# A change to a kernel

A Trainium2 kernel in Tile for eight cores. Each change is traced through the code before it is run; then its result is given, and at the end why.

## The inputs

From the reference program:

~~~python
kernel_name = 'mk_macaron_d1_jaxref_r8_fc5962'
_drawn_inputs = setup_float32
def setup_float32(seed: int=0):
    np.random.seed(seed)
    _w = jnp.asarray
    def _L0_attn_setup():
        import jax, jax.numpy as jnp
        import numpy as np
        B, S, D, H = (2, 256, 128, 16)
        HD = D // H
        MAX_BIAS = 8.0
        def _alibi_bias(T, Sk, dtype):
            slopes = (2.0 ** (-MAX_BIAS / H)) ** jnp.arange(1, H + 1, dtype=dtype)
            qpos = jnp.arange(T)[:, None]
            kpos = jnp.arange(Sk)[None, :]
            rel = -jnp.abs(kpos - qpos).astype(dtype)
            return slopes[:, None, None] * rel[None]
        key = jax.random.key(0)
        ks = jax.random.split(key, 5)
        sc = 1.0 / np.sqrt(D)
        return {'x': jax.random.normal(ks[0], (B, S, D), jnp.float32), 'Wq': jax.random.normal(ks[1], (D, D), jnp.float32) * sc, 'bq': jnp.zeros((D,), jnp.float32), 'Wk': jax.random.normal(ks[2], (D, D), jnp.float32) * sc, 'bk': jnp.zeros((D,), jnp.float32), 'Wv': jax.random.normal(ks[3], (D, D), jnp.float32) * sc, 'bv': jnp.zeros((D,), jnp.float32), 'Wo': jax.random.normal(ks[4], (D, D), jnp.float32) * sc, 'bo': jnp.zeros((D,), jnp.float32)}
    _L0_attn_in = _L0_attn_setup()
    def _L0_ffn_setup():
        import jax, jax.numpy as jnp
        import numpy as np
        B, T, D, E, TOP_K = (4, 512, 128, 8, 2)
        CAPACITY_FACTOR = 1.5
        key = jax.random.key(0)
        k1, k2, k3 = jax.random.split(key, 3)
        x = jax.random.normal(k1, (B, T, D), dtype=jnp.float32)
        Wr = jax.random.normal(k2, (E, D), dtype=jnp.float32) * 0.02
        We = jax.random.normal(k3, (E, D, D), dtype=jnp.float32) * 0.02
        return {'x': x, 'Wr': Wr, 'We': We}
    _L0_ffn_in = _L0_ffn_setup()
    _d = {'L0_attn_x': _L0_attn_in['x'], 'L0_attn_Wq': _L0_attn_in['Wq'], 'L0_attn_bq': _L0_attn_in['bq'], 'L0_attn_Wk': _L0_attn_in['Wk'], 'L0_attn_bk': _L0_attn_in['bk'], 'L0_attn_Wv': _L0_attn_in['Wv'], 'L0_attn_bv': _L0_attn_in['bv'], 'L0_attn_Wo': _L0_attn_in['Wo'], 'L0_attn_bo': _L0_attn_in['bo'], 'L0_ffn_Wr': _L0_ffn_in['Wr'], 'L0_ffn_We': _L0_ffn_in['We']}
    _x0 = _d['L0_attn_x']
    _d['L0_attn_x'] = jax.random.normal(jax.random.fold_in(jax.random.key(0), 1), (16, 512, 128), dtype=_x0.dtype)
    del _x0
    return _d
def setup_float32(seed=0):
    import zlib
    import numpy as np
    out = dict(_drawn_inputs(seed))
    spreads = {'L0_attn_bq': (0.0, 0.333),
     'L0_attn_bk': (0.0, 0.8),
     'L0_attn_bv': (0.0, 0.1),
     'L0_attn_bo': (0.0, 0.1)}
    factors = {}
    for name, (base, spread) in spreads.items():
        noise = np.random.default_rng([zlib.crc32(name.encode()), seed]).standard_normal(out[name].shape)
        drawn = base * np.exp(spread * noise) if base else spread * noise
        out[name] = jnp.asarray(drawn.astype(out[name].dtype))
    for name, factor in factors.items():
        out[name] = (out[name] * factor).astype(out[name].dtype)
    return out
def setup_inputs():
    return {k: jnp.asarray(v).astype(jnp.bfloat16) for k, v in setup_float32(0).items()}
~~~

## The kernel

This version passes the check below.

~~~python
import ml_dtypes
import numpy as np
import concourse.bass as bass
from concourse import mybir
F32 = mybir.dt.float32
BF16 = mybir.dt.bfloat16
ALU = mybir.AluOpType
ACTF = mybir.ActivationFunctionType
P = 128
NT = 4
NB = 2
E = 8
H = 16
HD = 8
CAP = 193.0
EPS = 1e-5
def input_shard_spec():
    return {"L0_attn_x": (("core_a", "core_b", "hbm"), None, None)}
def _consts():
    ident = np.eye(P, dtype=np.float32)
    tri = np.triu(np.ones((P, P), np.float32), 1)
    ones = np.ones((P, P), np.float32)
    cb = np.concatenate([ident, tri, ones], axis=1).astype(ml_dtypes.bfloat16)
    slopes = (2.0 ** (-8.0 / H)) ** np.arange(1, H + 1, dtype=np.float64)
    kl = np.arange(P, dtype=np.float64)[:, None, None]
    dl = np.arange(NT, dtype=np.float64)[None, :, None]
    w = np.exp(slopes[None, None, :] * (kl - 64 - 128 * dl))
    w[w < 1.2e-38] = 0.0
    winv = np.exp(-slopes[None, :] * (np.arange(P, dtype=np.float64)[:, None] - 64))
    qmask = (np.arange(P)[:, None] % 32 // HD == np.arange(4)[None, :])
    cf = np.concatenate([w.reshape(P, NT * H), winv, qmask], axis=1).astype(np.float32)
    return cb, cf
def bcast(ap, dim, n):
    shape = list(ap.shape)
    ap = ap.unsqueeze(dim)
    return ap.to_broadcast(shape[:dim] + [n] + shape[dim:])
def kernel(tc, ins, outs):
    nc = tc.nc
    x_in = ins["L0_attn_x"]
    out = outs[0]
    cb_np, cf_np = _consts()
    cb_d = nc.inline_tensor(cb_np, name="cb_d")
    cf_d = nc.inline_tensor(cf_np, name="cf_d")
    with (
        tc.sbuf_pool(name="const", bufs=1) as cp,
        tc.sbuf_pool(name="keep", bufs=1) as kp,
        tc.sbuf_pool(name="work", bufs=3) as wk,
        tc.sbuf_pool(name="pt", bufs=6) as ptp,
        tc.psum_pool(name="ps_s", bufs=2) as ps_s,
        tc.psum_pool(name="ps_av", bufs=1) as ps_av,
        tc.psum_pool(name="ps_m", bufs=3) as ps_m,
    ):
        x_sb = [kp.tile([P, NB, P], BF16, name=f"x{i}") for i in range(NT)]
        xv = x_in[:, :, :].rearrange("b (i p) d -> i p b d", p=P)
        cb = cp.tile([P, 3 * P], BF16, name="cb")
        cf = cp.tile([P, NT * H + H + 4], F32, name="cf")
        wr = cp.tile([P, E], BF16, name="wr")
        we = cp.tile([P, E, P], BF16, name="we")
        wq = cp.tile([P, P], BF16, name="wq")
        wk_ = cp.tile([P, P], BF16, name="wk_")
        wv = cp.tile([P, P], BF16, name="wv")
        wo = cp.tile([P, P], BF16, name="wo")
        bq = cp.tile([P, 1], BF16, name="bq")
        bv = cp.tile([P, 1], BF16, name="bv")
        bo = cp.tile([P, P], BF16, name="bo")
        nc.sync.dma_start(x_sb[0][:], xv[0])
        nc.scalar.dma_start(cb[:], cb_d[:, :])
        nc.gpsimd.dma_start(we[:], ins["L0_ffn_We"][:, :, :].rearrange("e d f -> d e f"))
        nc.sync.dma_start(wr[:], ins["L0_ffn_Wr"][:, :].rearrange("e d -> d e"))
        nc.scalar.dma_start(cf[:], cf_d[:, :])
        nc.sync.dma_start(x_sb[1][:], xv[1])
        nc.sync.dma_start(wq[:], ins["L0_attn_Wq"][:, :])
        nc.scalar.dma_start(wk_[:], ins["L0_attn_Wk"][:, :])
        nc.sync.dma_start(wv[:], ins["L0_attn_Wv"][:, :])
        nc.sync.dma_start(bq[:], ins["L0_attn_bq"][:].unsqueeze(1))
        nc.sync.dma_start(x_sb[2][:], xv[2])
        nc.sync.dma_start(x_sb[3][:], xv[3])
        nc.sync.dma_start(wo[:], ins["L0_attn_Wo"][:, :])
        nc.sync.dma_start(bv[:], ins["L0_attn_bv"][:].unsqueeze(1))
        nc.sync.dma_start(bo[:], ins["L0_attn_bo"][:].unsqueeze(0).to_broadcast([P, P]))
        ident = cb[:, 0:P]
        tri = cb[:, P : 2 * P]
        ones = cb[:, 2 * P : 3 * P]
        wtab = cf[:, 0 : NT * H].rearrange("p (t h) -> p t h", h=H)
        winv = cf[:, NT * H : NT * H + H]
        qmask = cf[:, NT * H + H :]
        mhalf = cp.tile([P, NB], F32, name="mhalf")
        nc.gpsimd.memset(mhalf[:], -0.5)
        bqf = cp.tile([P, 1], F32, name="bqf")
        nc.gpsimd.tensor_copy(bqf[:], bq[:])
        bvb = cp.tile([P, P], BF16, name="bvb")
        nc.gpsimd.tensor_copy(bvb[:], bv[:].to_broadcast([P, P]))
        vp = [
            [kp.tile([P, NT - j, H, 10], BF16, name=f"vp{b}_{j}") for j in range(NT)]
            for b in range(NB)
        ]
        for j in range(NT):
            for b in range(NB):
                nc.gpsimd.memset(vp[b][j][:, :, :, 9:10], 1.0)
                nc.gpsimd.tensor_copy(
                    vp[b][j][:, :, :, 8:9], wtab[:, 0 : NT - j, :].unsqueeze(3)
                )
        bo_bc = cp.tile([P, P], F32, name="bo_bc")
        kt = [kp.tile([P, NB, P], BF16, name=f"kt{i}") for i in range(NT)]
        qm = [[kp.tile([P, 4, P], BF16, name=f"qm{b}_{i}") for i in range(NT)] for b in range(NB)]
        x1b = [kp.tile([P, NB, P], F32, name=f"x1b{i}") for i in range(NT)]
        x2 = [kp.tile([P, NB, P], F32, name=f"x2_{i}") for i in range(NT)]
        mine = kp.tile([P, NT, NB, P], BF16, name="mine")
        sels = {}
        def layernorm_T(xin, tagp):
            st = wk.tile([P, NB, 6], F32, name="st")
            mv = wk.tile([P, NB, 2], F32, name="mv")
            for b in range(NB):
                nc.vector.bn_stats(st[:, b, :], xin[:, b, :])
            for b in range(NB):
                nc.vector.bn_aggr(mv[:, b, :], st[:, b, :])
            rs = wk.tile([P, NB], F32, name="rs")
            nc.gpsimd.tensor_scalar(rs[:], mv[:, :, 1], EPS, None, ALU.add)
            nc.gpsimd.tensor_tensor(rs[:], rs[:], mhalf[:], ALU.pow)
            xn = wk.tile([P, NB, P], BF16, name="xn")
            for b in range(NB):
                nc.vector.tensor_scalar(
                    xn[:, b, :], xin[:, b, :], mv[:, b, 0:1], rs[:, b : b + 1],
                    ALU.subtract, ALU.mult,
                )
            tp = ps_m.tile([P, NB, P], BF16, name="tp", tag="m")
            for b in range(NB):
                nc.tensor.transpose(tp[:, b, :], xn[:, b, :], ident)
            xt = wk.tile([P, NB, P], BF16, name="xt" + tagp)
            nc.vector.tensor_copy(xt[:], tp[:])
            return xt
        def moe(key, i, xin, xout):
            xt = layernorm_T(xin, "m")
            lg = ps_m.tile([P, NB, E], F32, name="lg", tag="m")
            for b in range(NB):
                nc.tensor.matmul(lg[:, b, :], xt[:, b, :], wr[:], start=True, stop=True)
            m8 = wk.tile([P, NB, 8], F32, name="m8")
            for b in range(NB):
                nc.vector.max(m8[:, b, :], lg[:, b, :])
            sel = kp.tile([P, NB, E], BF16, name=f"sel{key}{i}")
            sels[key, i] = sel
            nc.vector.tensor_tensor(
                sel[:], lg[:], m8[:, :, 1:2].to_broadcast([P, NB, E]), ALU.is_ge
            )
            dl = wk.tile([P, NB, E], F32, name="dl")
            nc.vector.tensor_tensor(
                dl[:], lg[:], m8[:, :, 0:1].to_broadcast([P, NB, E]), ALU.subtract
            )
            pos = ps_m.tile([P, NB, E], F32, name="pos", tag="m")
            for j in range(i + 1):
                nc.tensor.matmul(
                    pos[:], tri if j == i else ones, sels[key, j][:],
                    start=(j == 0), stop=(j == i),
                )
            ex = wk.tile([P, NB, E], F32, name="ex")
            nc.scalar.activation(ex[:], dl[:], ACTF.Exp)
            es = wk.tile([P, NB, E], F32, name="es")
            nc.vector.tensor_tensor(es[:], ex[:], sel[:], ALU.mult)
            den = wk.tile([P, NB], F32, name="den")
            nc.vector.tensor_reduce(den[:], es[:], axis=mybir.AxisListType.X, op=ALU.add)
            rd = wk.tile([P, NB], F32, name="rd")
            nc.vector.reciprocal(rd[:], den[:])
            gk = wk.tile([P, NB, E], F32, name="gk")
            nc.vector.scalar_tensor_tensor(gk[:], pos[:], CAP, es[:], ALU.is_lt, ALU.mult)
            g = wk.tile([P, NB, E], F32, name="g")
            nc.vector.scalar_tensor_tensor(
                g[:], gk[:], 0.5, rd[:].unsqueeze(2).to_broadcast([P, NB, E]),
                ALU.mult, ALU.mult,
            )
            yg = wk.tile([P, E, NB, P], BF16, name="yg")
            for b in range(NB):
                for hf in range(2):
                    y = ps_m.tile([P, 4, P], F32, name="y", tag="m")
                    nc.tensor.matmul(
                        y[:], xt[:, b, :], we[:, 4 * hf : 4 * hf + 4, :], start=True, stop=True
                    )
                    nc.vector.tensor_tensor(
                        yg[:, 4 * hf : 4 * hf + 4, b, :], y[:],
                        g[:, b, 4 * hf : 4 * hf + 4].unsqueeze(2).to_broadcast([P, 4, P]),
                        ALU.mult,
                    )
            mo = ps_m.tile([P, NB, P], F32, name="mo", tag="m")
            for e in range(E):
                nc.tensor.matmul(
                    mo[:], ident, yg[:, e, :, :], start=(e == 0), stop=(e == E - 1)
                )
            nc.vector.tensor_tensor(xout, xin[:], mo[:], ALU.add)
        def qkv(i, x1):
            xt = layernorm_T(x1, "a")
            nc.gpsimd.tensor_tensor(
                x1b[i][:], x1[:], bo_bc[:].unsqueeze(1).to_broadcast([P, NB, P]), ALU.add
            )
            qk = ps_m.tile([P, 2, NB, P], F32, name="qk", tag="m")
            nc.tensor.matmul(qk[:, 0], wq[:], xt[:], start=True, stop=True)
            nc.tensor.matmul(qk[:, 1], wk_[:], xt[:], start=True, stop=True)
            nc.vector.tensor_copy(kt[i][:], qk[:, 1])
            for b in range(NB):
                nc.vector.scalar_tensor_tensor(
                    qm[b][i][:], qk[:, 0, b, :].unsqueeze(1).to_broadcast([P, 4, P]),
                    bqf[:], qmask.unsqueeze(2).to_broadcast([P, 4, P]), ALU.add, ALU.mult,
                )
            v = ps_m.tile([P, NB, P], F32, name="v", tag="m")
            for b in range(NB):
                nc.tensor.matmul(v[:, b, :], xt[:, b, :], wv[:], start=True, stop=True)
            for b in range(NB):
                nd = NT - i
                vb = v[:, b, :].rearrange("p (h d) -> p h d", d=HD)
                nc.vector.tensor_tensor(
                    vp[b][i][:, :, :, 0:8],
                    vb.unsqueeze(1).to_broadcast([P, nd, H, HD]),
                    wtab[:, 0:nd, :].unsqueeze(3).to_broadcast([P, nd, H, HD]),
                    ALU.mult,
                )
        def attn(i, b):
            av = ps_av.tile([P, H, 10], F32, name="av")
            n = 0
            for j in range(i + 1):
                for hf in range(2):
                    s = ps_s.tile([P, 2, 4, P], F32, name="s")
                    for g2 in range(2):
                        r = 32 * (2 * hf + g2)
                        nc.tensor.matmul(
                            s[:, g2], kt[j][r : r + 32, b, :], qm[b][i][r : r + 32, :, :],
                            start=True, stop=True,
                        )
                    pt = ptp.tile([P, 8, P], BF16, name="pt")
                    nc.scalar.activation(
                        pt[:], s[:].rearrange("p a c q -> p (a c) q"), ACTF.Exp,
                        scale=float(HD) ** -0.5,
                    )
                    if j == i:
                        nc.gpsimd.affine_select(
                            out=pt[:], in_=pt[:], pattern=[[0, 8], [1, P]],
                            compare_op=ALU.is_ge, fill=0.0, base=0, channel_multiplier=-1,
                        )
                    for hh in range(8):
                        h = 8 * hf + hh
                        nc.tensor.matmul(
                            av[:, h, :], pt[:, hh, :], vp[b][j][:, i - j, h, :],
                            start=(n == 0), stop=(n == 16 * (i + 1) - 1),
                            skip_group_check=True,
                        )
                        n += 1
            rc = wk.tile([P, H], F32, name="rc")
            nc.vector.reciprocal(rc[:], av[:, :, 8])
            o = wk.tile([P, H, HD], BF16, name="o")
            nc.vector.tensor_tensor(
                o[:], av[:, :, 0:8], rc[:].unsqueeze(2).to_broadcast([P, H, HD]), ALU.mult
            )
            ot_ps = ps_m.tile([P, P], BF16, name="ot_ps", tag="m")
            nc.tensor.transpose(ot_ps[:], o[:].rearrange("p h d -> p (h d)"), ident)
            ot = wk.tile([P, P], BF16, name="ot")
            nc.vector.tensor_copy(ot[:], ot_ps[:])
            wo_ps = ps_m.tile([P, P], F32, name="wo_ps", tag="m")
            nc.tensor.matmul(wo_ps[:], ot[:], wo[:], start=True, stop=True)
            nc.vector.tensor_tensor(x2[i][:, b, :], x1b[i][:, b, :], wo_ps[:], ALU.add)
        x1 = [kp.tile([P, NB, P], F32, name=f"x1_{i}") for i in range(NT)]
        moe("a", 0, x_sb[0], x1[0][:])
        bop = ps_m.tile([P, P], F32, name="bop", tag="m")
        nc.tensor.matmul(bop[:], bvb[:], wo[:], start=True, stop=True)
        nc.vector.tensor_tensor(bo_bc[:], bop[:], bo[:], ALU.add)
        qkv(0, x1[0])
        for i in range(NT):
            for b in range(NB):
                attn(i, b)
            if i + 1 < NT:
                moe("a", i + 1, x_sb[i + 1], x1[i + 1][:])
                qkv(i + 1, x1[i + 1])
            moe("b", i, x2[i], mine[:, i])
        every = kp.tile([P, 8, NT * NB * P], BF16, name="every")
        with tc.collective(
            replica_groups=[list(range(8))], shared_outs=[every[:]], sems=1
        ) as cc:
            (recv,) = cc.sems
            cc.remote_dma_broadcast_einops(
                every[:], mine[:].rearrange("p i b d -> p (i b d)"),
                remote_sem=recv, repeat="R p f -> S p R f",
            )
            cc.wait_inc(recv, 16, acquire=[every[:]])
        ov = out[:, :, :].rearrange("(r b) (i p) d -> r p i b d", b=NB, p=P)
        engs = [nc.sync, nc.scalar]
        for r in range(8):
            ev = every[:, r, :].rearrange("p (i b d) -> p i b d", b=NB, d=P)
            for b in range(NB):
                engs[(r + b) % 2].dma_start(out=ov[r, :, :, b], in_=ev[:, :, b])
~~~

## The check

Each version is built for the chip and then run in the instruction-level simulator with its race detector on. The run must end, and the outputs must be finite and agree with the reference within bounds. A version can fail by a data race, a semaphore race, a deadlock, NaN or inf, wrong values, a read of memory that it has not written, or a refusal by the build. The simulator fills memory that was never written with NaN and refuses most reads of bytes that still belong to an earlier tile. Tile gives a tile its slot at its first write; tiles of one tag take their slots in the order in which the code first writes them, while other ready work may be reordered; a deadlock over slots is found when the kernel is built. The race detector takes semaphore waits and drains, with what follows from them, as order. Queue order serves between TensorE's matmuls and transposes, except in the row-tile case below; on another engine it does not order a compute instruction's write after an earlier compute instruction's read, whatever the distance. It also counts as data races, when nothing orders them, two engines on one PSUM bank and 32-partition quadrant, reads included; two matmuls from different row tiles of one tiling mode into one bank and quadrant; and two Pool instructions in which different Q7 cores both read or both write the same 16 partitions, the cores being counted from each operand's start partition. A wait on an engine's compute instruction covers its earlier compute instructions. Most reads of SBUF or PSUM bytes last written under another tensor's name are refused, padding included.

## Change 1, to the kernel above

~~~diff
--- before.py
+++ after.py
@@ -87,9 +87,7 @@
         mhalf = cp.tile([P, NB], F32, name="mhalf")
         nc.gpsimd.memset(mhalf[:], -0.5)
         bqf = cp.tile([P, 1], F32, name="bqf")
-        nc.gpsimd.tensor_copy(bqf[:], bq[:])
         bvb = cp.tile([P, P], BF16, name="bvb")
-        nc.gpsimd.tensor_copy(bvb[:], bv[:].to_broadcast([P, P]))
         vp = [
             [kp.tile([P, NT - j, H, 10], BF16, name=f"vp{b}_{j}") for j in range(NT)]
             for b in range(NB)
@@ -97,40 +95,47 @@
         for j in range(NT):
             for b in range(NB):
                 nc.gpsimd.memset(vp[b][j][:, :, :, 9:10], 1.0)
-                nc.gpsimd.tensor_copy(
-                    vp[b][j][:, :, :, 8:9], wtab[:, 0 : NT - j, :].unsqueeze(3)
-                )
         bo_bc = cp.tile([P, P], F32, name="bo_bc")
         kt = [kp.tile([P, NB, P], BF16, name=f"kt{i}") for i in range(NT)]
         qm = [[kp.tile([P, 4, P], BF16, name=f"qm{b}_{i}") for i in range(NT)] for b in range(NB)]
         x1b = [kp.tile([P, NB, P], F32, name=f"x1b{i}") for i in range(NT)]
-        x2 = [kp.tile([P, NB, P], F32, name=f"x2_{i}") for i in range(NT)]
+        x2 = [kp.tile([P, NB, P], BF16, name=f"x2_{i}") for i in range(NT)]
         mine = kp.tile([P, NT, NB, P], BF16, name="mine")
         sels = {}
-        def layernorm_T(xin, tagp):
+        def setup_late():
+            nc.gpsimd.tensor_copy(bvb[:], bv[:].to_broadcast([P, P]))
+            bop = ps_m.tile([P, P], F32, name="bop", tag="m")
+            nc.tensor.matmul(bop[:], bvb[:], wo[:], start=True, stop=True)
+            nc.vector.tensor_tensor(bo_bc[:], bop[:], bo[:], ALU.add)
+        def stats(xin):
             st = wk.tile([P, NB, 6], F32, name="st")
             mv = wk.tile([P, NB, 2], F32, name="mv")
             for b in range(NB):
                 nc.vector.bn_stats(st[:, b, :], xin[:, b, :])
-            for b in range(NB):
                 nc.vector.bn_aggr(mv[:, b, :], st[:, b, :])
+            ve = wk.tile([P, NB], F32, name="ve")
             rs = wk.tile([P, NB], F32, name="rs")
-            nc.gpsimd.tensor_scalar(rs[:], mv[:, :, 1], EPS, None, ALU.add)
-            nc.gpsimd.tensor_tensor(rs[:], rs[:], mhalf[:], ALU.pow)
-            xn = wk.tile([P, NB, P], BF16, name="xn")
+            nc.vector.tensor_scalar(ve[:], mv[:, :, 1], EPS, None, ALU.add)
+            nc.gpsimd.tensor_tensor(rs[:], ve[:], mhalf[:], ALU.pow)
+            return mv, rs
+        def transposed(xc, act):
+            tp = ps_m.tile([P, NB, P], BF16, name="tp", tag="m")
+            for b in range(NB):
+                nc.tensor.transpose(tp[:, b, :], xc[:, b, :], ident)
+            xt = wk.tile([P, NB, P], BF16, name="xt")
+            if act:
+                nc.scalar.copy(xt[:], tp[:])
+            else:
+                nc.vector.tensor_copy(xt[:], tp[:])
+            return xt
+        def moe(key, i, xin, xout, act=False):
+            mv, rs = stats(xin)
+            xc = wk.tile([P, NB, P], BF16, name="xc")
             for b in range(NB):
                 nc.vector.tensor_scalar(
-                    xn[:, b, :], xin[:, b, :], mv[:, b, 0:1], rs[:, b : b + 1],
-                    ALU.subtract, ALU.mult,
-                )
-            tp = ps_m.tile([P, NB, P], BF16, name="tp", tag="m")
-            for b in range(NB):
-                nc.tensor.transpose(tp[:, b, :], xn[:, b, :], ident)
-            xt = wk.tile([P, NB, P], BF16, name="xt" + tagp)
-            nc.vector.tensor_copy(xt[:], tp[:])
-            return xt
-        def moe(key, i, xin, xout):
-            xt = layernorm_T(xin, "m")
+                    xc[:, b, :], xin[:, b, :], mv[:, b, 0:1], None, ALU.subtract
+                )
+            xt = transposed(xc, act)
             lg = ps_m.tile([P, NB, E], F32, name="lg", tag="m")
             for b in range(NB):
                 nc.tensor.matmul(lg[:, b, :], xt[:, b, :], wr[:], start=True, stop=True)
@@ -142,31 +147,30 @@
             nc.vector.tensor_tensor(
                 sel[:], lg[:], m8[:, :, 1:2].to_broadcast([P, NB, E]), ALU.is_ge
             )
-            dl = wk.tile([P, NB, E], F32, name="dl")
-            nc.vector.tensor_tensor(
-                dl[:], lg[:], m8[:, :, 0:1].to_broadcast([P, NB, E]), ALU.subtract
-            )
+            mid = wk.tile([P, NB], F32, name="mid")
+            nc.vector.tensor_tensor(mid[:], m8[:, :, 0], m8[:, :, 1], ALU.add)
+            dd = wk.tile([P, NB, E], F32, name="dd")
+            nc.vector.scalar_tensor_tensor(
+                dd[:], mid[:].unsqueeze(2).to_broadcast([P, NB, E]), -0.5, lg[:],
+                ALU.mult, ALU.add,
+            )
+            rsb = rs[:].unsqueeze(2).to_broadcast([P, NB, E])
+            dr = wk.tile([P, NB, E], F32, name="dr")
+            nc.vector.tensor_tensor(dr[:], dd[:], rsb, ALU.mult)
+            th = wk.tile([P, NB, E], F32, name="th")
+            nc.scalar.activation(th[:], dr[:], ACTF.Tanh)
             pos = ps_m.tile([P, NB, E], F32, name="pos", tag="m")
             for j in range(i + 1):
                 nc.tensor.matmul(
                     pos[:], tri if j == i else ones, sels[key, j][:],
                     start=(j == 0), stop=(j == i),
                 )
-            ex = wk.tile([P, NB, E], F32, name="ex")
-            nc.scalar.activation(ex[:], dl[:], ACTF.Exp)
-            es = wk.tile([P, NB, E], F32, name="es")
-            nc.vector.tensor_tensor(es[:], ex[:], sel[:], ALU.mult)
-            den = wk.tile([P, NB], F32, name="den")
-            nc.vector.tensor_reduce(den[:], es[:], axis=mybir.AxisListType.X, op=ALU.add)
-            rd = wk.tile([P, NB], F32, name="rd")
-            nc.vector.reciprocal(rd[:], den[:])
-            gk = wk.tile([P, NB, E], F32, name="gk")
-            nc.vector.scalar_tensor_tensor(gk[:], pos[:], CAP, es[:], ALU.is_lt, ALU.mult)
+            gs = wk.tile([P, NB, E], F32, name="gs")
+            nc.vector.scalar_tensor_tensor(gs[:], pos[:], CAP, sel[:], ALU.is_lt, ALU.mult)
+            gr = wk.tile([P, NB, E], F32, name="gr")
+            nc.vector.scalar_tensor_tensor(gr[:], gs[:], 0.25, rsb, ALU.mult, ALU.mult)
             g = wk.tile([P, NB, E], F32, name="g")
-            nc.vector.scalar_tensor_tensor(
-                g[:], gk[:], 0.5, rd[:].unsqueeze(2).to_broadcast([P, NB, E]),
-                ALU.mult, ALU.mult,
-            )
+            nc.vector.scalar_tensor_tensor(g[:], th[:], 1.0, gr[:], ALU.add, ALU.mult)
             yg = wk.tile([P, E, NB, P], BF16, name="yg")
             for b in range(NB):
                 for hf in range(2):
@@ -185,15 +189,22 @@
                     mo[:], ident, yg[:, e, :, :], start=(e == 0), stop=(e == E - 1)
                 )
             nc.vector.tensor_tensor(xout, xin[:], mo[:], ALU.add)
-        def qkv(i, x1):
-            xt = layernorm_T(x1, "a")
+        def qkv(i, x1, act=False):
+            mv, rs = stats(x1)
+            xn = wk.tile([P, NB, P], BF16, name="xn")
+            for b in range(NB):
+                nc.vector.tensor_scalar(
+                    xn[:, b, :], x1[:, b, :], mv[:, b, 0:1], rs[:, b : b + 1],
+                    ALU.subtract, ALU.mult,
+                )
+            xt = transposed(xn, act)
             nc.gpsimd.tensor_tensor(
                 x1b[i][:], x1[:], bo_bc[:].unsqueeze(1).to_broadcast([P, NB, P]), ALU.add
             )
             qk = ps_m.tile([P, 2, NB, P], F32, name="qk", tag="m")
             nc.tensor.matmul(qk[:, 0], wq[:], xt[:], start=True, stop=True)
             nc.tensor.matmul(qk[:, 1], wk_[:], xt[:], start=True, stop=True)
-            nc.vector.tensor_copy(kt[i][:], qk[:, 1])
+            nc.scalar.copy(kt[i][:], qk[:, 1])
             for b in range(NB):
                 nc.vector.scalar_tensor_tensor(
                     qm[b][i][:], qk[:, 0, b, :].unsqueeze(1).to_broadcast([P, 4, P]),
@@ -254,19 +265,27 @@
             wo_ps = ps_m.tile([P, P], F32, name="wo_ps", tag="m")
             nc.tensor.matmul(wo_ps[:], ot[:], wo[:], start=True, stop=True)
             nc.vector.tensor_tensor(x2[i][:, b, :], x1b[i][:, b, :], wo_ps[:], ALU.add)
-        x1 = [kp.tile([P, NB, P], F32, name=f"x1_{i}") for i in range(NT)]
-        moe("a", 0, x_sb[0], x1[0][:])
-        bop = ps_m.tile([P, P], F32, name="bop", tag="m")
-        nc.tensor.matmul(bop[:], bvb[:], wo[:], start=True, stop=True)
-        nc.vector.tensor_tensor(bo_bc[:], bop[:], bo[:], ALU.add)
-        qkv(0, x1[0])
+        x1 = [kp.tile([P, NB, P], BF16, name=f"x1_{i}") for i in range(NT)]
+        moe("a", 0, x_sb[0], x1[0][:], act=True)
+        nc.gpsimd.tensor_copy(bqf[:], bq[:])
+        for j in range(NT):
+            for b in range(NB):
+                nc.gpsimd.tensor_copy(
+                    vp[b][j][:, :, :, 8:9], wtab[:, 0 : NT - j, :].unsqueeze(3)
+                )
+        setup_late()
+        qkv(0, x1[0], act=True)
+        moe("a", 1, x_sb[1], x1[1][:], act=True)
+        qkv(1, x1[1], act=True)
         for i in range(NT):
             for b in range(NB):
                 attn(i, b)
-            if i + 1 < NT:
-                moe("a", i + 1, x_sb[i + 1], x1[i + 1][:])
-                qkv(i + 1, x1[i + 1])
-            moe("b", i, x2[i], mine[:, i])
+            if i + 2 < NT:
+                moe("a", i + 2, x_sb[i + 2], x1[i + 2][:])
+                qkv(i + 2, x1[i + 2])
+            if i >= 1:
+                moe("b", i - 1, x2[i - 1], mine[:, i - 1])
+        moe("b", NT - 1, x2[NT - 1], mine[:, NT - 1])
         every = kp.tile([P, 8, NT * NB * P], BF16, name="every")
         with tc.collective(
             replica_groups=[list(range(8))], shared_outs=[every[:]], sems=1
~~~

### Trace

1. The diff, hunk by hunk:
 - The Pool copies into `bqf`, `bvb` and column 8 of each `vp[b][j]` leave the head of the kernel. The `memset` of column 9 stays.
 - `x2` becomes BF16. `setup_late` holds the `bvb` copy, the `bop` matmul (tag "m") and the `bo_bc` add.
 - `layernorm_T` splits into `stats` (`st`, `mv`, new `ve`, `rs`) and `transposed` (`tp` in tag "m", a single tag `xt`, a copy on ScalarE when `act`).
 - `moe` uses `xc`, centred but not scaled. The exp softmax is replaced by `mid`, `dd`, `dr`, `th`, `gs`, `gr`, `g`.
 - `qkv` builds its own `xn`, and `kt` is copied by ScalarE.
 - The driver makes `x1` BF16, runs `moe` a and `qkv` for 0 and 1 first, then runs them two ahead, with `moe` b one behind.

2. Who writes the moved bytes before the first read? `bqf` is written after `moe("a", 0, ...)`, and its first reader is the `qm` instruction in `qkv(0)`, later in the code. Column 8 of all eight `vp` tiles is written before `qkv(0)`. The `av` matmuls read `vp[b][j][:, i - j, h, :]`, ten columns: 0 to 7 from `qkv(j)`, 8 from the moved copy, 9 from the early `memset`. `bvb` is written in `setup_late` ahead of the `bop` matmul, and `bo_bc` ahead of the `x1b` add in `qkv(0)`. Every reader comes later in code under the same tile name, so Tile records a RAW edge for each. Closed.

3. Are the `vp` shapes right in the moved loop? For j = 0 the destination is [P,4,16,1] and the source `wtab[:, 0:4, :]` unsqueezed is [P,4,16,1]. For j = 3 both are [P,1,16,1]. They match.

4. The driver's loop:
 - Before it: a0, qkv0, a1, qkv1.
 - i = 0: attn(0,·), a2, qkv2; no b.
 - i = 1: attn(1,·), a3, qkv3, b0.
 - i = 2: attn(2,·), b1.
 - i = 3: attn(3,·), b2; after the loop, b3.

 Does `attn(i)` find `kt[j]`, `qm[b][i]`, `vp[b][j]` for j ≤ i? attn(2) needs qkv2, which comes at i = 0; attn(3) needs qkv3, which comes at i = 1. Does `pos` find its `sels[key, j]`? Key a is created in order 0,1,2,3 and key b in order 0,1,2,3, and tile i reads j ≤ i. `mine[:, 0..3]` is entirely written before the collective. `x2[i - 1]` is filled by both b of attn(i-1). The order holds.

5. The algebra of the gate. The old weight was 0.5·exp(l−m1)/Σ over two selected entries. With unscaled logits u and l = rs·u, `dd` = u − 0.5(m1+m2), and `dr` = rs·dd. For the top entry it is (l1−l2)/2, for the second −(l1−l2)/2. The weight of the top one is sigmoid(l1−l2) = 0.5(1+tanh((l1−l2)/2)). So 0.5·weight = 0.25(1+`th`). `gr` is `gs`·0.25·`rs`, the extra `rs` restoring the scale that `xc` lacks in `y`. `gs` is (`pos` < 193)·`sel`, the same mask as before. Unselected experts get zero through `sel`. Selection on u equals selection on l because `rs` is positive. The formula agrees.

6. Do the changed roundings matter? `xc` is rounded to BF16 before scaling, where `xn` was rounded after; the relative error is alike. A few near ties may choose another expert, but the passing version also carried BF16 rounding into the logits. With `We` at 0.02 the normalised product is about 0.02·√128 ≈ 0.23 per element before a gate of at most 0.5, against x of order one. `x1` and `x2` in BF16 add about 2⁻⁹ relative each, and `mine`, the result, is BF16 already. `bn_stats` outputs stay F32, and `pos` is integer counts accumulated in F32. The numerical bound is not printed; this leaves a small risk only.

7. Operand legality:
 - `mid` adds two SBUF views, both from partition 0.
 - `dd` takes `mid` from SBUF and `lg` from PSUM: one PSUM tensor input, as the Trainium skill's PSUM page allows VectorE. `gs` takes `pos` from PSUM and `sel` from SBUF.
 - `gr`, `g`, `dr` have only SBUF inputs.
 - Pool's `pow` takes `ve`, `mhalf`, `rs`, all SBUF. Pool's `x1b` add mixes BF16 `x1` with F32 `bo_bc`; the elementwise path computes in fp32. No Pool operand is in PSUM.
 - ScalarE reads `tp` as BF16 in PSUM at element alignment, and writes BF16 to SBUF, not to PSUM, so the narrow-write rule is not touched.
 - `Tanh` shares a set with `Exp`.

 All shapes are [P,NB,E] or [P,NB]. No operand is refused.

8. Does ScalarE's `kt` copy collide with VectorE's `qm` reads? `qk` is 2·2·128·4 = 2048 bytes, one bank. ScalarE reads `qk[:, 1]` while VectorE reads `qk[:, 0, b, :]`, and read against read on one bank counts as a collision. The two are accesses of one tile, and Tile's bank tracking serialises any same-bank pair of two engines within a tensor. So a semaphore stands between them. The other new ScalarE reader, of `tp`, is the sole non-TensorE reader of that tile, and it waits for both transposes. The next tenant of the slot waits for the release, which depends on all accessors. Closed by the tile-wide tracking.

9. Slots. Tag "m" has three. In `moe`: `tp` 1, `lg` 2, `pos` 3, first `y` takes `tp`'s, whose last reader (the `xt` copy) lies earlier. `lg`'s last reader `dd` and `pos`'s last reader `gs` also precede the `y` matmuls. Second `y` follows into `lg`'s slot, third into `pos`'s, and so on. `bop` lies between finished groups. In `qkv`, `tp`, `qk`, `v` are drained in turn. Tag `xt` is now shared by `moe` and `qkv` with three slots; each `xt` has its last reader within its own call. Could a first write wait on a reader that itself waits for a later slot? Every release depends on instructions earlier in the code, so following code order always frees the slot. No cycle.

10. Neighbours on Pool: `pow` in `stats` now follows a VectorE `ve` instead of an in-place Pool pair, which removes a Pool RAW. All Pool operands start at partition 0, so each core keeps its own 16 partitions. Tile supplies semaphores for `ve` to `pow` and for `rs` to VectorE. The third reuse of `rs` or `ve` waits for its earlier readers through the slot release.

11. Space: `x1` and `x2` halve, one `xt` tag disappears, and the added small tiles are at most 64 bytes of data each, `xc` 512. SBUF growth is slight. PSUM stays 4 banks for `s`, 1 for `av`, 3 for "m", exactly 8.

12. Weighing. No fault was found. The riskiest new access is `nc.scalar.copy(kt[i][:], qk[:, 1])` beside VectorE's reads of the same bank, closed by Tile's serialising within the tile `qk`. What remains is wrong values from BF16 `x1`, `x2` and shifted near-tie routing, which step 6 estimates as small. The forecast is a pass.

Verdict before the run: it passes the check (chance of passing: 88 in 100).

### Result

The version passed the check.

## Why change 1 passed

A near version read memory that it had not written, or went out of bounds:

~~~text
concourse.bass_interp.WorkerFailure: Worker process crashed during simulation: 1 (exit code 1), 2 (exit code 1), 3 (exit code 1), 4 (exit code 1), 5 (exit code 1), 6 (exit code 1), 7 (exit code 1), 8 (exit code 1)
Worker 1 raised RuntimeError: Attempt to read data for sbuf tensor bo_bc_165 (id: 32) accessed memory that's uninitialized
(The other workers' errors are in this exception's `raised`, and on stderr.)
~~~

From that version to this one:

~~~diff
--- before.py
+++ after.py
@@ -274,6 +274,6 @@
                     vp[b][j][:, :, :, 8:9], wtab[:, 0 : NT - j, :].unsqueeze(3)
                 )
+        setup_late()
         qkv(0, x1[0], act=True)
-        setup_late()
         moe("a", 1, x_sb[1], x1[1][:], act=True)
         qkv(1, x1[1], act=True)
~~~

The place that could most easily break is `bo_bc`. Before the change it was filled by the `bop` matmul and the add between `moe("a", 0, ...)` and `qkv(0, x1[0])`. The change moves that work into `setup_late()`, so the position of one call decides whether the bytes exist when `qkv(0)` reads them in `x1[:], bo_bc[:].unsqueeze(1).to_broadcast([P, NB, P]), ALU.add`.

Here `setup_late()` stands directly before `qkv(0, x1[0], act=True)`. Tile derives dependencies from accesses in the order the code makes them, so the Pool add gets a RAW edge on the VectorE write of `bo_bc`, which in turn depends on `bop` and `bvb`.

The near version differs only in calling `setup_late()` after `qkv(0, ...)`. There the read is traced before any write; no RAW edge can be made, and the later write would only be ordered after the read. Its message names that tensor: a read of `bo_bc_165` "accessed memory that's uninitialized". The message does not name the instruction; likely it is the `x1b` add of `qkv(0)`, the first reader in code order.

The other moved writes, `bqf` and column 8 of `vp`, also precede their first readers, and the run found no unwritten read.

On a chip. No chip run of this version is shown, and a pass in the simulator leaves that open.

The trace in hindsight. The forecast was right. Step 2 decided it: it places the `bo_bc` write in `setup_late` "ahead of the `x1b` add in `qkv(0)`", the very order the near version breaks. Step 12 ranks the `kt` copy as "the riskiest new access"; the near version's run shows that the placement of `setup_late()` was a live risk too. Two side remarks are false, neither bearing on the forecast. Step 11's "SBUF growth is slight" is wrong, since SBUF use falls: `x1` and `x2` give up 4096 bytes per partition, while the work pool gains about 192. Step 7's "All shapes are [P,NB,E] or [P,NB]" does not hold for the `x1b` add and the ScalarE copies it lists, which work on [P,NB,P]. Step 6 rested on an estimate against unprinted bounds; the pass settles that doubt for the check's inputs, and settles in the simulator the `kt`/`qm` bank doubt of step 8; the slot doubt of step 9 was settled when the kernel was built.

To carry over. When a change moves setup work into a helper called later, find the first reader of every tile the helper fills and confirm that the call stands before it in code order, since Tile makes no dependency on a write traced after the read.
